# A change to a kernel

A Trainium2 kernel in raw Bass. Each change is traced through the code before it is run; then its result is given, and at the end why.

## The inputs

From the reference program:

~~~python
kernel_name = 'mk_vit_tower_d2_tok_img256_r4_dd1f3c'
~~~

The reference program's inputs, by name, type and shape:

~~~text
x: float32 [8, 3, 128, 128]
L0_tok_conv_w: float32 [64, 3, 16, 16]
L0_tok_conv_b: float32 [64]
L0_tok_ln_w: float32 [64]
L0_tok_ln_b: float32 [64]
L0_tok_qkv_w: float32 [192, 64]
L0_tok_qkv_b: float32 [192]
L0_tok_proj_w: float32 [64, 64]
L0_tok_proj_b: float32 [64]
L0_tok_ff_w1: float32 [256, 64]
L0_tok_ff_b1: float32 [256]
L0_tok_ff_w2: float32 [64, 256]
L0_tok_ff_b2: float32 [64]
L0_attn_Wq: float32 [64, 64]
L0_attn_bq: float32 [64]
L0_attn_Wk: float32 [64, 64]
L0_attn_bk: float32 [64]
L0_attn_Wv: float32 [64, 64]
L0_attn_bv: float32 [64]
L0_ffn_ln1_w: float32 [64]
L0_ffn_ln2_w: float32 [64]
L0_ffn_wq: float32 [64, 64]
L0_ffn_wk: float32 [32, 64]
L0_ffn_wv: float32 [32, 64]
L0_ffn_wo: float32 [64, 64]
L0_ffn_router_w: float32 [8, 64]
L0_ffn_w1: float32 [8, 170, 64]
L0_ffn_w2: float32 [8, 64, 170]
L0_ffn_w3: float32 [8, 170, 64]
L1_attn_Wqkv: float32 [192, 64]
L1_attn_ln1_g: float32 [64]
L1_attn_ln1_b: float32 [64]
L1_attn_W1: float32 [64, 64]
L1_attn_b1: float32 [64]
L1_attn_W2: float32 [64, 64]
L1_attn_b2: float32 [64]
L1_attn_ln2_g: float32 [64]
L1_attn_ln2_b: float32 [64]
L1_ffn_gate_w: float32 [64, 8]
L1_ffn_gate_b: float32 [8]
L1_ffn_w1: float32 [8, 64, 256]
L1_ffn_b1: float32 [8, 256]
L1_ffn_w2: float32 [8, 256, 64]
L1_ffn_b2: float32 [8, 64]
~~~

## The kernel

This version passes the check below. Parts that the changes do not touch are left out, as marked.

~~~python
from contextlib import ExitStack
import numpy as np
import concourse.bass as bass
from concourse import mybir
F32 = mybir.dt.float32
F32R = mybir.dt.float32r
BF16 = mybir.dt.bfloat16
U32 = mybir.dt.uint32
ALU = mybir.AluOpType
ACT = mybir.ActivationFunctionType
AX_X = mybir.AxisListType.X
P = 128
B, D, N = 8, 64, 64
T = B * N
NC = T // P
KC = 3 * 16 * 16 // P
HF = 256
NE = 8
HID = int(8 / 3 * D)
HC = -(-NE * HID // P)
HALF = T // 2
CAP = -(-5 * T // (4 * NE))
NEG = -1e30
COMB_DVE = (1, 2, 3, 4, 5, 7)
NORMS = ["emb", "pre_attn", "pre_ffn", "rms", "pre_l1", "l1a", "l1b", "pre_moe"]
KEEP_CLOCK = {
    ("in_conv", 0): (24, 1),
}
RING = 5
LEAD = 3
LAG = 3
PAT_PARTS = [slice(0, 2), slice(2, 4), slice(4, KC)]
FLOAT_MAX = float(np.finfo(np.float32).max)
INF_TO = 1e4
def layout(parts):
    at, n = {}, 0
    for name, width in parts:
        at[name] = (n, n + width)
        n += width
    return at, n
ROWS, ROWS_N = layout([("ln_w", D), ("ln_b", D), ("pe", D), ("ff_b2", D), ("ln1_g", D), ("ln1_b", D),
                       ("ln2_g", D), ("ln2_b", D)])
COLS, COLS_N = layout([("conv_b", 1), ("ff_b2", 1), ("ln1_w", 1), ("ln2_w", 1), ("moe_b1", 2 * NE)])
# ... lines 44 to 47 left out
CON, CON_N = layout([("ident", P), ("mask8", 8), ("vmask8", D), ("mask4", 4), ("vmask4", D), ("cos", N),
                     ("sin", N), ("causal", N), ("pair", P), ("bm", 72), ("iota8", NE), ("slots", CAP),
                     ("slotid", 1), ("expert", NE)])
def vit_tower(nc: bass.Bass, pat, wconv, rows, cols, w65, w64, ff2, f13, fw2, m1, m2, mb2, con, sel, tri, out):
    with ExitStack() as ctx:
        def sb(name, shape, dt=F32):
            return ctx.enter_context(nc.sbuf_tensor(name, shape, dt))
        def sem(name):
            return ctx.enter_context(nc.semaphore(name))
        ps = ctx.enter_context(nc.psum_tensor("ps", [P, 8, 512], F32))
# ... lines 58 to 61 left out
        ff2_s = sb("ff2_s", [P, 2, D])
        fw2s = sb("fw2s", [P, HC, 2, D], F32R)
        m2_s = sb("m2_s", [P, NE, 2, D])
        mb2_s = sb("mb2_s", [CAP, NE, D])
# ... lines 66 to 68 left out
        def row(name):
            return rows_s[:, ROWS[name][0]:ROWS[name][1]]
        def col(name, n=P):
            return cols_s[0:n, COLS[name][0]:COLS[name][1]]
        def w5(name):
            return w65_s[:, W65[name][0]:W65[name][1]]
        def w4(name):
            return w64_s[:, W64[name][0]:W64[name][1]]
        def con_(name, n=P):
            return con_s[0:n, CON[name][0]:CON[name][1]]
        ident = con_("ident")
        idle = sb("idle", [P, 512], BF16)
        spare = sb("spare", [1, 2])
        f13h = sb("f13h", [P, 2, HC * P], F32R)
        f13l = sb("f13l", [P, 2, HC * P], F32R)
        m1h = sb("m1h", [P, NE, 2 * P], F32R)
        m1l = sb("m1l", [P, NE, 2 * P], F32R)
        lnb_pe = sb("lnb_pe", [P, D])
        mhalf = sb("mhalf", [P, 2 * NC])
        def stats_tiles(name):
            return sb(name + "_st", [P, NC, 6]), sb(name + "_mv", [P, NC, 2]), sb(name + "_ve", [P, NC, 2]), \
                sb(name + "_rs", [P, NC, 2])
        ln = {k: stats_tiles(k) for k in NORMS}
        yn = sb("yn", [P, NC, D])
        h0 = sb("h0", [P, NC, D])
        mx8 = sb("mx8", [P, NC, 8])
        ri8 = sb("ri8", [P, NC, 4, 2])
# ... lines 96 to 115 left out
        fl = sb("fl", [P, NC, 2, D])
        flT = sb("flT", [P, T])
        fs = sb("fs", [P, T], F32R)
        top8 = sb("top8", [P, NC, 8])
# ... lines 120 to 144 left out
        lsu1 = sb("lsu1", [P, NC])
        prob = sb("prob", [P, NC])
        oh1 = sb("oh1", [P, NC, 8])
        oh1b = sb("oh1b", [P, NC, 8], BF16)
        code = sb("code", [P, NC])
        with ExitStack() as first_stages:
            def early(name, shape, dt=F32):
                return first_stages.enter_context(nc.sbuf_tensor(name, shape, dt))
            pat_s = early("pat_s", [P, KC, T])
            wconv_s = early("wconv_s", [P, KC, D])
            conv_f = early("conv_f", [D, T])
            g0 = early("g0", [P, 2, T])
            k8x = early("k8x", [P, NC, 8, N])
            s8 = early("s8", [P, NC, 8, N])
# ... lines 159 to 163 left out
            tri_f = early("tri_f", [P, 2, P])
            fw2_s = early("fw2_s", [P, HC, D])
            f13_s = early("f13_s", [P, 2, HC * P])
            m1_s = early("m1_s", [P, NE, 2 * P])
            rope = early("rope", [P, 2, NC, 2, N])
            aqk = early("aqk", [D, 2, T])
            sa = early("sa", [P, NC, P])
            paT = early("paT", [P, NC, P])
            h0T = early("h0T", [D + 1, T])
            fT = early("fT", [D + 1, T])
            o8T = early("o8T", [D + 1, T])
            o4T = early("o4T", [D, T])
            r3T = early("r3T", [D, T])
            k4x, s4, pT4 = k8x[:, :, 0:4, :], s8[:, :, 0:4, :], pT8[:, :, 0:2, :]
        x1T = sb("x1T", [D + 1, T])
        g5 = sb("g5", [D + 1, T])
        x7T = sb("x7T", [D + 1, T])
        v1 = sb("v1", [P, NC, 2, 72])
        h4a = sb("h4a", [P, NC, D])
        x5T = sb("x5T", [D, T])
        eq = sb("eq", [D, T])
        rq = sb("rq", [D, T])
        phq = sb("phq", [D, T])
        ek = sb("ek", [P, NC, D])
        rk = sb("rk", [P, NC, D])
        phk = sb("phk", [P, NC, D])
        t5 = sb("t5", [P, NC, D])
        y5 = sb("y5", [P, NC, D])
        yn5 = sb("yn5", [P, NC, D])
        x1 = sb("x1", [P, NC, D])
        y6 = sb("y6", [P, NC, D])
        yn6 = sb("yn6", [P, NC, D])
        h4b = sb("h4b", [P, NC, D])
        kv = sb("kv", [D, B, 72])
        x7 = sb("x7", [P, NC, D])
        x7s = sb("x7s", [P, NC, 2, D], F32R)
        posn = sb("posn", [P, NC, 8])
        codt = sb("codt", [P, NC, 8])
        keep = sb("keep", [P, NC, 8])
        with ExitStack() as first_experts:
            def moe(name, shape, dt=F32):
                return first_experts.enter_context(nc.sbuf_tensor(name, shape, dt))
            asil = moe("asil", [P, 2, T])
            hgb = moe("hgb", [P, RING, T])
            hgs = moe("hgs", [P, RING, 2, T], F32R)
            moeT = moe("moeT", [P, T])
        disp = sb("disp", [P, NC, NE, CAP], F32R)
        bufT = sb("bufT", [P, NE, CAP], F32R)
        codb = sb("codb", [CAP, T])
        combT = sb("combT", [CAP, NE, T], F32R)
        hid = sb("hid", [P, NE, 2, CAP])
        ybf = sb("ybf", [CAP, NE, D])
        ybs = sb("ybs", [CAP, NE, 2, D], F32R)
        ylow = sb("ylow", [P, NC, D])
        y7 = sb("y7", [P, NC, D])
        finite = sb("finite", [P, NC, D], U32)
        above = sb("above", [P, NC, D])
        below = sb("below", [P, NC, D])
        ynum = sb("ynum", [P, NC, D])
        h6 = sb("h6", [P, NC, D])
        in_conv, in_pat, in_small, in_w, in_big = sem("in_conv"), [sem("in_pat%d" % n) for n in range(len(PAT_PARTS))], \
            sem("in_small"), sem("in_w"), sem("in_big")
        out_stored = sem("out_stored")
        dve_step, act_step, pool_step = sem("dve_step"), sem("act_step"), sem("pool_step")
        S = {}
        for name in """k8_copy q8_copy pT8_act flT hid_dve combT_pool prob ylow idle late_setup hgh hgl setup mconst conv_ps conv_f conv_t h0 h0_ps h0T ff1a_ps g0
            ff2a_ps fT qk8_ps v8_ps k8 k8x v8 s8_ps s8 p8 pT8_ps pT8 o8_ps o8 o8T_ps o8T proj_ps h1 h1T_ps
            h1T ff1b_ps g1 ff2b_ps h2 n2 n2T_ps n2T aqk_ps av_ps aqk av sa_ps sa pa paT_ps paT oa_ps h3 r3
            r3T_ps r3T q4_ps k4_ps v4_ps q4bd k4x v4 s4_ps s4 p4 pT4_ps pT4 o4_ps o4 o4T_ps o4T wo_ps x4 fl
            flT_ps fs rt_ps lse lexp gpart gT_ps gT split a_ps b_ps gc_ps asil sb hgb moe_ps moeT moeTb_ps h4
            x5 x5T_ps x5T lq_ps lkv_ps eq ek phq phk kv_ps kv t5_ps y5 x1 x1T_ps x1T l1h_ps g5 l1y_ps y6 x7
            x7T_ps x7T g_ps lse1 lex1 oh1b cum_ps disp bufT_ps bufT code cod_ps codb combT hid_ps hid y_ps
            ybs comb_ps h6 variance rstd""".split():
            S[name] = sem(name)
        block = ctx.enter_context(nc.Block())
        def norm_count(name, h):
            return 2 * NORMS.index(name) + h + 1
        def half(h):
            return slice(h * HALF, (h + 1) * HALF)
        def chunks(h):
            return slice(2 * h, 2 * h + 2)
        def tok(c):
            return slice(c * P, (c + 1) * P)
        def bank(h, i):
            return ps[:, 4 * h + i, :]
        @block.sync
        def _(sp):
            sp.dma_start(wconv_s[:], wconv).then_inc(in_conv, 16)
            sp.dma_start(cols_s[:], cols).then_inc(in_conv, 16)
            for n, at in enumerate(PAT_PARTS):
                sp.dma_start(pat_s[:, at], pat[:, at]).then_inc(in_pat[n], 16)
            sp.dma_start(con_s[:], con).then_inc(in_small, 16)
            sp.dma_start(rows_s[:], rows).then_inc(in_small, 16)
            sp.dma_start(w65_s[:], w65).then_inc(in_w, 16)
            sp.dma_start(ff2_s[:], ff2).then_inc(in_w, 16)
            sp.dma_start(w64_s[:], w64).then_inc(in_w, 16)
            sp.dma_start(f13_s[:], f13).then_inc(in_big, 16)
            sp.dma_start(m1_s[:], m1).then_inc(in_big, 16)
            sp.dma_start(fw2_s[:], fw2).then_inc(in_big, 16)
            sp.dma_start(sel_f[:], sel).then_inc(in_big, 16)
            sp.dma_start(m2_s[:], m2).then_inc(in_big, 16)
            sp.dma_start(mb2_s[:], mb2).then_inc(in_big, 16)
            sp.dma_start(tri_f[:], tri).then_inc(in_big, 16)
            for h in range(2):
                sp.wait_ge(S["h6"], h + 1)
                sp.dma_start(out.rearrange("(c p) d -> p c d", p=P)[:, chunks(h)], h6[:, chunks(h)]).then_inc(
                    out_stored, 16)
            sp.wait_ge(out_stored, 32)
        @block.gpsimd
        def _(pool):
            pool.memset(mhalf[:], -0.5).then_inc(S["mconst"], 1)
            pool.memset(q_bd[:], 0.0)
            pool.memset(q4_bd[:], 0.0).then_inc(S["setup"], 1)
            def rsqrt(name, n):
                for h in range(2):
                    pool.wait_ge(S["variance"], norm_count(name, h))
                    ve, rs = ln[name][2], ln[name][3]
                    pool.tensor_tensor(rs[:, chunks(h), 0:n], ve[:, chunks(h), 0:n],
                                       mhalf[:, 0:2 * n].rearrange("p (c n) -> p c n", n=n),
                                       ALU.pow).then_inc(S["rstd"], 1)
            pool.wait_ge(S["mconst"], 1)
            rsqrt("emb", 1)
            pool.wait_ge(in_big, 16 * 7)
            pool.tensor_copy(sel_s[:], sel_f[:])
            pool.tensor_copy(tri_s[:], tri_f[:]).then_inc(S["split"], 1)
            pool.wait_ge(S["split"], 3)
            for j in range(2):
                pool.tensor_tensor(f13l[:, j], f13_s[:, j], f13h[:, j], ALU.subtract)
            pool.tensor_tensor(fw2s[:, :, 1], fw2_s[:], fw2s[:, :, 0], ALU.subtract)
            pool.tensor_tensor(m1l[:], m1_s[:], m1h[:], ALU.subtract).then_inc(S["split"], 1)
            rsqrt("pre_attn", 1)
            rsqrt("pre_ffn", 2)
            rsqrt("rms", 1)
            for i in range(HC):
                pool.wait_ge(S["hgh"], i + 1)
                if i >= RING:
                    pool.wait_ge(S["moe_ps"], i - RING + 1)
                pool.tensor_tensor(hgs[:, i % RING, 1], hgb[:, i % RING], hgs[:, i % RING, 0],
                                   ALU.subtract).then_inc(S["hgl"], 1)
            pool.memset(v1[:], 0.0).then_inc(S["late_setup"], 1)
            for n, tile in enumerate((x1T, g5, x7T)):
                pool.wait_ge(S["late_setup"], n + 1)
                pool.memset(tile[D:D + 1, :], 1.0).then_inc(S["late_setup"], 1)
            pool.wait_ge(S["late_setup"], 4)
            rsqrt("pre_l1", 1)
            rsqrt("l1a", 1)
            rsqrt("l1b", 1)
            rsqrt("pre_moe", 1)
            pool.wait_ge(S["codb"], 1)
            for e in range(NE):
                if e not in COMB_DVE:
                    pool.tensor_scalar(combT[:, e], codb[:], con_("slotid", CAP), float(128 * e), ALU.subtract,
                                       ALU.is_equal).then_inc(S["combT_pool"], 1)
        @block.vector
        def _(dve):
            steps = [0]
            def link(ins):
                steps[0] += 1
                ins.then_inc(dve_step, 1)
                dve.wait_ge(dve_step, steps[0])
            def stats(name, src, h, eps):
                st, mv_, ve, _ = ln[name]
                for c in range(2 * h, 2 * h + 2):
                    last = dve.bn_stats(st[:, c, :], src[:, c - 2 * h, :])
                link(last)
                for c in range(2 * h, 2 * h + 2):
                    last = dve.bn_aggr(mv_[:, c, :], st[:, c, :])
                link(last)
                dve.tensor_scalar(ve[:, chunks(h), 0:1], mv_[:, chunks(h), 1:2], eps, None,
                                  ALU.add).then_inc(S["variance"], 1)
            def mean(name, c):
                return ln[name][1][:, c, 0:1]
            def rstd(name, c, i=0):
                return ln[name][3][:, c, i:i + 1]
            dve.memset(spare[:], 0.0)
            dve.memset(idle[:], 0.0).then_inc(S["idle"], 1)
            for tile in (h0T, fT, o8T):
                dve.memset(tile[D:D + 1, :], 1.0)
            dve.memset(v8[:, :, :, 16:18], 0.0)
            link(dve.memset(v4[:, :, :, 32:34], 0.0))
            for i in range(2):
                dve.memset(v8[i * N:(i + 1) * N, :, :, 16 + i:17 + i], 1.0)
                last = dve.memset(v4[i * N:(i + 1) * N, :, :, 32 + i:33 + i], 1.0)
            last.then_inc(S["setup"], 1)
            dve.wait_ge(in_small, 32)
            link(dve.tensor_tensor(lnb_pe[:], row("ln_b"), row("pe"), ALU.add))
            for h in range(2):
                dve.wait_ge(S["conv_t"], h + 1)
                stats("emb", bank(h, 1)[:, 0:P].rearrange("p (c d) -> p c d", c=2), h, 1e-5)
            for h in range(2):
                dve.wait_ge(S["rstd"], norm_count("emb", h))
                for c in range(2 * h, 2 * h + 2):
                    src = bank(h, 1)[:, (c % 2) * D:(c % 2 + 1) * D]
# ... lines 357 to 359 left out
                for c in range(2 * h, 2 * h + 2):
                    last = dve.scalar_tensor_tensor(h0[:, c, :], yn[:, c, :], rstd("emb", c), lnb_pe[:], ALU.mult,
                                                    ALU.add)
                last.then_inc(S["h0"], 1)
            dve.wait_ge(S["setup"], 2)
            for h in range(2):
                dve.wait_ge(S["k8_copy"], h + 1)
                dve.tensor_tensor(k8x[:, chunks(h)],
                                  k8[:, chunks(h), :].unsqueeze(2).to_broadcast([P, 2, 8, N]),
# ... lines 369 to 393 left out
            for h in range(2):
                dve.wait_ge(S["proj_ps"], h + 1)
                dve.tensor_tensor(h1[:, chunks(h)], bank(h, 1)[:, 0:P].rearrange("p (c d) -> p c d", c=2),
                                  h0[:, chunks(h)], ALU.add).then_inc(S["h1"], 1)
            for h in range(2):
                dve.wait_ge(S["h1"], h + 1)
# ... lines 400 to 523 left out
            for h in range(2):
                dve.wait_ge(S["flT_ps"], h + 1)
                dve.tensor_scalar(flT[:, half(h)], bank(h, 0)[:, 0:HALF], col("ln2_w"), None, ALU.mult).then_inc(
                    S["flT"], 1)
            for h in range(2):
                dve.wait_ge(S["flT"], h + 1)
                link(dve.tensor_copy(fs[:, half(h)], flT[:, half(h)]))
                dve.tensor_tensor(fs[D:P, half(h)], flT[D:P, half(h)], fs[D:P, half(h)],
                                  ALU.subtract).then_inc(S["fs"], 1)
            dve.wait_ge(S["rt_ps"], 1)
# ... lines 534 to 555 left out
            def product(i):
                dve.wait_ge(S["asil"], i + 1)
                dve.wait_ge(S["b_ps"], i + 1)
                if i >= RING:
                    dve.wait_ge(S["hgl"], i - RING + 1)
                dve.tensor_tensor(hgb[:, i % RING], asil[:, i % 2], ps[:, (3, 7)[i % 2], :],
                                  ALU.mult).then_inc(S["sb"], 1)
# ... lines 563 to 579 left out
            for h in range(2):
# ... lines 581 to 584 left out
                last.then_inc(S["x5"], 1)
            dve.wait_ge(S["late_setup"], 1)
            for i in range(2):
                last = dve.memset(v1[i * N:(i + 1) * N, :, i, D:72], 1.0)
            link(last)
            for h in range(2):
# ... lines 591 to 593 left out
                for i in range(2):
                    rr = slice(i * N, (i + 1) * N)
                    dve.tensor_copy(v1[rr, chunks(h), i, 0:D], src[rr, :, 1, :])
                dve.scalar_tensor_tensor(phk[:, chunks(h)], ek[:, chunks(h)], 1.0, rk[:, chunks(h)], ALU.min,
                                         ALU.add).then_inc(S["phk"], 1)
# ... lines 599 to 687 left out
            link(dve.tensor_reduce(lsu1[:], lex1[:], AX_X, ALU.add))
            dve.reciprocal(prob[:], lsu1[:]).then_inc(S["prob"], 1)
            dve.wait_ge(S["cod_ps"], 1)
            dve.tensor_copy(codb[:], ps[0:CAP, 3, :]).then_inc(S["codb"], 1)
            dve.wait_ge(S["codb"], 1)
            def slot_columns(eng, e):
                return eng.tensor_scalar(combT[:, e], codb[:], con_("slotid", CAP), float(128 * e), ALU.subtract,
                                         ALU.is_equal)
            def hidden(e):
                dve.wait_ge(S["hid_ps"], e + 1)
                k = COLS["moe_b1"][0] + 2 * e + 1
                dve.tensor_scalar(hid[:, e, 1], ps[:, (2, 6)[e % 2], 0:CAP], cols_s[:, k:k + 1], 0.0, ALU.add,
                                  ALU.max).then_inc(S["hid_dve"], 1)
            for e in range(NE):
                hidden(e)
# ... lines 703 to 711 left out
            for h in range(2):
                cs = chunks(h)
                dve.wait_ge(S["ylow"], h + 1)
                for c in range(2):
                    last = dve.scalar_tensor_tensor(y7[:, 2 * h + c], ps[:, (1, 7)[h], c * P:c * P + D],
                                                    prob[:, 2 * h + c:2 * h + c + 1], ylow[:, 2 * h + c], ALU.mult,
                                                    ALU.add)
                link(last)
                dve.tensor_scalar(finite[:, cs], y7[:, cs], 0.0, 0.0, ALU.mult, ALU.is_equal)
                dve.tensor_scalar(above[:, cs], y7[:, cs], FLOAT_MAX, INF_TO, ALU.is_gt, ALU.mult)
                link(dve.tensor_scalar(below[:, cs], y7[:, cs], -FLOAT_MAX, -INF_TO, ALU.is_lt, ALU.mult))
                link(dve.tensor_tensor(ynum[:, cs], above[:, cs], below[:, cs], ALU.add))
                link(dve.copy_predicated(ynum[:, cs], finite[:, cs], y7[:, cs]))
                dve.tensor_tensor(h6[:, cs], ynum[:, cs], h5[:, cs], ALU.add).then_inc(S["h6"], 1)
        @block.scalar
        def _(act):
            def evac(dst, src, ready, n, done, bias=None):
                act.wait_ge(S[ready], n)
                if bias is None:
                    act.activation(dst, src, ACT.Copy).then_inc(S[done], 1)
                else:
                    act.activation(dst, src, ACT.Identity, bias=bias).then_inc(S[done], 1)
            def load_table(func):
                act.activation(spare[:, 1:2], spare[:, 0:1], func).then_inc(act_step, 1)
                loads[0] += 1
                act.wait_ge(act_step, loads[0])
            loads = [0]
            act.wait_ge(S["idle"], 1)
            load_table(ACT.Gelu_apprx_tanh)
            act.wait_ge(in_conv, 32)
            for h in range(2):
                evac(conv_f[:, half(h)], bank(h, 0)[0:D, 0:HALF], "conv_ps", h + 1, "conv_f", col("conv_b", D))
            for h in range(2):
                evac(h0T[0:D, half(h)], bank(h, 2)[0:D, 0:HALF], "h0_ps", h + 1, "h0T")
            for h in range(2):
                act.wait_ge(S["ff1a_ps"], h + 1)
                act.activation(g0[:, :, half(h)], bank(h, 3).rearrange("p (j t) -> p j t", j=2),
                               ACT.Gelu_apprx_tanh).then_inc(S["g0"], 1)
            load_table(ACT.Exp)
            for h in range(2):
                evac(fT[0:D, half(h)], bank(h, 0)[0:D, 0:HALF], "ff2a_ps", h + 1, "fT", col("ff_b2", D))
            act.wait_ge(S["setup"], 2)
            for h in range(2):
                act.wait_ge(S["qk8_ps"], h + 1)
                pq = bank(h, 1).rearrange("p (w c i t) -> p w c i t", w=2, c=2, i=2)
                for w, dst in ((1, lambda rr, i: k8[rr, chunks(h), :]),
                               (0, lambda rr, i: q_bd[rr, chunks(h), i * N:(i + 1) * N])):
                    for i in range(2):
                        rr = slice(i * D, (i + 1) * D)
                        last = act.activation(dst(rr, i), pq[rr, w, :, i, :], ACT.Copy)
                    last.then_inc(S["k8_copy" if w else "q8_copy"], 1)
            act.wait_ge(in_big, 16 * 7)
            for j in range(2):
                last = act.activation(f13h[:, j], f13_s[:, j], ACT.Copy)
            last.then_inc(S["split"], 1)
            act.activation(fw2s[:, :, 0], fw2_s[:], ACT.Copy)
            act.activation(m1h[:], m1_s[:], ACT.Copy).then_inc(S["split"], 1)
            for c in range(NC):
                act.wait_ge(S["s8"], c + 1)
                act.activation(s8[:, c], s8[:, c], ACT.Exp).then_inc(S["p8"], 1)
            for c in range(1, NC, 2):
                evac(pT8[:, c], bank(c // 2, 2).rearrange("p (g t) -> p g t", g=4), "pT8_ps", c + 1, "pT8_act")
            load_table(ACT.Gelu_apprx_tanh)
            for h in range(2):
                evac(o8T[0:D, half(h)], bank(h, 0)[0:D, 0:HALF], "o8T_ps", h + 1, "o8T")
            for h in range(2):
                evac(h0T[0:D, half(h)], bank(h, 2)[0:D, 0:HALF], "h1T_ps", h + 1, "h1T")
            for h in range(2):
                act.wait_ge(S["ff1b_ps"], h + 1)
                act.activation(g0[:, :, half(h)], bank(h, 3).rearrange("p (j t) -> p j t", j=2),
                               ACT.Gelu_apprx_tanh).then_inc(S["g1"], 1)
            load_table(ACT.Exp)
            for h in range(2):
                evac(fT[0:D, half(h)], bank(h, 1)[0:D, 0:HALF], "n2T_ps", h + 1, "n2T")
            for h in range(2):
                evac(aqk[:, :, half(h)], bank(h, 2)[0:D, :].rearrange("p (w t) -> p w t", w=2), "aqk_ps", h + 1, "aqk")
            for h in range(2):
                act.wait_ge(S["sa"], h + 1)
                for c in range(2 * h, 2 * h + 2):
                    act.activation(sa[:, c], sa[:, c], ACT.Exp, bias=nmx[:, c:c + 1],
                                   accum_out=suma[:, c:c + 1]).then_inc(S["pa"], 1)
            for h in range(2):
                act.wait_ge(S["r3T_ps"], h + 1)
                act.activation(r3T[:, half(h)], bank(h, 3)[0:D, 0:HALF], ACT.Copy,
                               scale=col("ln1_w", D)).then_inc(S["r3T"], 1)
            for c in range(NC):
                act.wait_ge(S["s4"], c + 1)
                act.activation(s4[:, c], s4[:, c], ACT.Exp).then_inc(S["p4"], 1)
            for h in range(2):
                evac(pT4[:, chunks(h)], bank(h, 0).rearrange("p (c g t) -> p c g t", c=2, g=2), "pT4_ps", h + 1, "pT4")
            for h in range(2):
                evac(o4T[:, half(h)], bank(h, 2)[0:D, 0:HALF], "o4T_ps", h + 1, "o4T")
            act.wait_ge(S["lse"], 1)
            act.activation(lexp[:], lse[:], ACT.Exp).then_inc(S["lexp"], 1)
            load_table(ACT.Silu)
            def silu(i):
                act.wait_ge(S["a_ps"], i + 1)
                if i >= 2:
                    act.wait_ge(S["sb"], i - 1)
                act.activation(asil[:, i % 2], ps[:, (0, 4)[i % 2], :], ACT.Silu).then_inc(S["asil"], 1)
            def first_part(i):
                act.wait_ge(S["hgb"], i + 1)
                if i >= RING:
                    act.wait_ge(S["moe_ps"], i - RING + 1)
                act.activation(hgs[:, i % RING, 0], hgb[:, i % RING], ACT.Copy).then_inc(S["hgh"], 1)
            silu(0)
            silu(1)
            for h in range(2):
                evac(gT[:, half(h)], bank(h, 2)[0:2 * NE, 0:HALF], "gT_ps", h + 1, "gT")
            for i in range(2, LEAD):
                silu(i)
            for i in range(HC):
# ... lines 824 to 828 left out
            for h in range(2):
                act.activation(moeT[:, half(h)], ps[:, 6, half(h)], ACT.Copy).then_inc(S["moeT"], 1)
            for h in range(2):
                evac(x5T[:, half(h)], bank(h, 3)[0:D, 0:HALF], "x5T_ps", h + 1, "x5T")
# ... lines 833 to 841 left out
            for h in range(2):
                evac(x1T[0:D, half(h)], bank(h, 0)[0:D, 0:HALF], "x1T_ps", h + 1, "x1T")
            for h in range(2):
                act.wait_ge(S["l1h_ps"], h + 1)
                act.activation(g5[0:D, half(h)], bank(h, 1)[0:D, 0:HALF], ACT.Gelu).then_inc(S["g5"], 1)
            load_table(ACT.Exp)
            for h in range(2):
                evac(x7T[0:D, half(h)], bank(h, 3)[0:D, 0:HALF], "x7T_ps", h + 1, "x7T")
            for h in range(2):
                act.wait_ge(S["lse1"], h + 1)
                act.activation(lex1[:, chunks(h)], lse1[:, chunks(h)], ACT.Exp).then_inc(S["lex1"], 1)
            for i in range(2):
                act.wait_ge(S["bufT_ps"], i + 1)
                act.activation(bufT[:, 4 * i:4 * i + 4], ps[:, (2, 6)[i], 0:4 * CAP].rearrange("p (e s) -> p e s", e=4),
                               ACT.Copy).then_inc(S["bufT"], 1)
            for e in range(NE):
                act.wait_ge(S["hid_ps"], e + 1)
                k = COLS["moe_b1"][0] + 2 * e
                act.activation(hid[:, e, 0], ps[:, (0, 4)[e % 2], 0:CAP], ACT.Relu,
                               bias=cols_s[:, k:k + 1]).then_inc(S["hid"], 1)
            act.wait_ge(S["prob"], 1)
            for h in range(2):
                act.wait_ge(S["comb_ps"], h + 1)
                for c in range(2):
                    last = act.activation(ylow[:, 2 * h + c], ps[:, (1, 7)[h], c * P + D:(c + 1) * P], ACT.Copy,
                                          scale=prob[:, 2 * h + c:2 * h + c + 1])
                last.then_inc(S["ylow"], 1)
        @block.tensor
        def _(pe):
            def flip(dst, src, n=P):
                return pe.transpose(dst, src, con_s[0:n, 0:n])
            def keep_clock(awaited, i):
                n, b = KEEP_CLOCK.get((awaited, i), (0, 0))
                for _ in range(n):
                    pe.matmul(ps[:, b, 0:HALF], idle[:, 0:P], idle[:, 0:HALF], start=True, stop=True)
            pe.wait_ge(S["idle"], 1)
            keep_clock("in_conv", 0)
            pe.wait_ge(in_conv, 32)
            for n, at in enumerate(PAT_PARTS):
                pe.wait_ge(in_pat[n], 16)
                for h in range(2):
# ... lines 883 to 885 left out
                    if at.stop == KC:
                        last.then_inc(S["conv_ps"], 1)
            keep_clock("in_small", 0)
            pe.wait_ge(in_small, 32)
            for h in range(2):
                keep_clock("conv_f", h)
                pe.wait_ge(S["conv_f"], h + 1)
                for c in range(2):
                    last = flip(bank(h, 1)[:, c * D:(c + 1) * D], conv_f[:, tok(2 * h + c)], D)
                last.then_inc(S["conv_t"], 1)
            def rows_to_features(h, b, src, ready, done, need=None):
                keep_clock(ready, h)
                pe.wait_ge(S[ready], need if need else h + 1)
                for c in range(2):
                    last = flip(bank(h, b)[0:D, tok(c)], src[:, 2 * h + c, :])
                last.then_inc(S[done], 1)
            for h in range(2):
                rows_to_features(h, 2, h0, "h0", "h0_ps")
            keep_clock("in_w", 0)
            pe.wait_ge(in_w, 48)
            pe.wait_ge(S["setup"], 2)
            def ff1(h, src, ready, done):
                keep_clock(ready, h)
                pe.wait_ge(S[ready], h + 1)
                for j in range(2):
                    last = pe.matmul(bank(h, 3)[:, j * HALF:(j + 1) * HALF], w5("ff1")[:, j * P:(j + 1) * P],
                                     src[:, half(h)], start=True, stop=True)
                last.then_inc(S[done], 1)
            for h in range(2):
                ff1(h, h0T, "h0T", "ff1a_ps")
            for h in range(2):
                keep_clock("g0", h)
                pe.wait_ge(S["g0"], h + 1)
                for j in range(2):
                    last = pe.matmul(bank(h, 0)[0:D, 0:HALF], ff2_s[:, j, :], g0[:, j, half(h)],
                                     start=(j == 0), stop=(j == 1))
                last.then_inc(S["ff2a_ps"], 1)
# ... lines 923 to 934 left out
            for c in range(NC):
                keep_clock("k8x", c)
                pe.wait_ge(S["k8x"], c // 2 + 1)
                pe.wait_ge(S["q8_copy"], c // 2 + 1)
                pe.matmul(bank(c // 2, (3, 0)[c % 2]), q_bd[:, c, :], k8x[:, c].rearrange("p g k -> p (g k)"),
                          start=True, stop=True).then_inc(S["s8_ps"], 1)
# ... lines 941 to 950 left out
            for c in range(NC):
                keep_clock("pT8", c)
                pe.wait_ge(S["pT8_act"] if c % 2 else S["pT8"], c // 2 + 1)
                pe.wait_ge(S["v8"], c // 2 + 1)
                pe.wait_ge(S["s8"], min(NC, 2 * (c // 2) + 2))
# ... lines 956 to 972 left out
            for h in range(2):
                ff1(h, h0T, "h1T", "ff1b_ps")
            for h in range(2):
                keep_clock("g1", h)
                pe.wait_ge(S["g1"], h + 1)
                for c in range(2):
                    for j in range(2):
                        last = pe.matmul(bank(h, 0)[:, c * D:(c + 1) * D], g0[:, j, tok(2 * h + c)], ff2_s[:, j, :],
                                         start=(j == 0), stop=(j == 1))
                last.then_inc(S["ff2b_ps"], 1)
# ... lines 983 to 1017 left out
            for h in range(2):
                keep_clock("r3T", h)
                pe.wait_ge(S["r3T"], h + 1)
                for w, (a, b, done) in enumerate((("fq", "fqr", "q4_ps"), ("fk", "fkr", "k4_ps"))):
                    pe.matmul(bank(h, w)[:, 0:HALF], w4(a), r3T[:, half(h)], start=True, stop=True)
                    pe.matmul(bank(h, w)[:, HALF:T], w4(b), r3T[:, half(h)], start=True,
# ... lines 1024 to 1027 left out
                        last = pe.matmul(bank(h, 2)[i * N:(i + 1) * N, b * D:(b + 1) * D], r3T[:, t0:t0 + N],
                                         w4("fv"), start=True, stop=True)
                last.then_inc(S["v4_ps"], 1)
            for c in range(NC):
                keep_clock("k4x", c)
                pe.wait_ge(S["k4x"], c // 2 + 1)
                pe.matmul(bank(c // 2, 3)[:, (c % 2) * 256:(c % 2 + 1) * 256], q4_bd[:, c, :],
                          k4x[:, c].rearrange("p g k -> p (g k)"), start=True, stop=True).then_inc(S["s4_ps"], 1)
            for h in range(2):
                for c in range(2 * h, 2 * h + 2):
                    keep_clock("p4", c)
                    pe.wait_ge(S["p4"], c + 1)
                    for g in range(2):
                        at = (c % 2) * 256 + g * P
                        last = flip(bank(h, 0)[:, at:at + P],
                                    s4[:, c].rearrange("p g k -> p (g k)")[:, g * P:(g + 1) * P])
                last.then_inc(S["pT4_ps"], 1)
            for c in range(NC):
                keep_clock("pT4", c)
                pe.wait_ge(S["pT4"], c // 2 + 1)
                pe.wait_ge(S["v4"], c // 2 + 1)
                for i in range(2):
                    for g in range(2):
                        at = (c % 2) * 68 + g * 34
                        last = pe.matmul(bank(c // 2, 1)[i * N:(i + 1) * N, at:at + 34],
                                         pT4[:, c, g, i * N:(i + 1) * N], v4[:, 2 * c + i, g, :], start=True, stop=True)
                last.then_inc(S["o4_ps"], 1)
            for h in range(2):
                rows_to_features(h, 2, o4, "o4", "o4T_ps", 2 * h + 2)
            for h in range(2):
                keep_clock("o4T", h)
                pe.wait_ge(S["o4T"], h + 1)
                for c in range(2):
                    last = pe.matmul(bank(h, 3)[:, c * D:(c + 1) * D], o4T[:, tok(2 * h + c)], w4("fo"),
                                     start=True, stop=True)
                last.then_inc(S["wo_ps"], 1)
            for h in range(2):
                keep_clock("fl", h)
                pe.wait_ge(S["fl"], h + 1)
                for c in range(2):
                    last = flip(bank(h, 0)[:, tok(c)], fl[:, 2 * h + c].rearrange("p w d -> p (w d)"))
                last.then_inc(S["flT_ps"], 1)
            keep_clock("fs", 0)
            pe.wait_ge(S["flT"], 2)
            for c in range(NC):
                last = pe.matmul(ps[:, 1, c * NE:(c + 1) * NE], flT[0:D, tok(c)], w4("router"), start=True, stop=True)
            last.then_inc(S["rt_ps"], 1)
            pe.wait_ge(S["fs"], 2)
            keep_clock("split", 0)
            pe.wait_ge(S["split"], 4)
            def up(i):
                if i >= 2:
                    pe.wait_ge(S["asil"], i - 1)
                    pe.wait_ge(S["sb"], i - 1)
                for j, b, done in ((0, (0, 4)[i % 2], "a_ps"), (1, (3, 7)[i % 2], "b_ps")):
                    pe.matmul(ps[:, b, :], f13h[:, j, i * P:(i + 1) * P], fs[:], start=True, stop=False)
                    pe.matmul(ps[:, b, :], f13l[:, j, i * P:(i + 1) * P], fs[:], start=False,
                              stop=True).then_inc(S[done], 1)
            def gates(i):
                if i >= 2:
                    pe.wait_ge(S["hgb"], i - 1)
                pe.matmul(ps[:, (1, 5)[i % 2], :], sel_s[:, i * P:(i + 1) * P], gT[:], start=True,
                          stop=True).then_inc(S["gc_ps"], 1)
            up(0)
            up(1)
            keep_clock("gpart", 0)
            pe.wait_ge(S["gpart"], 1)
            for h in range(2):
                for c in range(2):
                    last = flip(bank(h, 2)[0:2 * NE, tok(c)],
                                gpart[:, 2 * h + c].rearrange("p w e -> p (w e)").bitcast(F32))
                last.then_inc(S["gT_ps"], 1)
            keep_clock("gT", 0)
            pe.wait_ge(S["gT"], 2)
            def down(i):
                pe.wait_ge(S["hgl"], i + 1)
                both = fw2s[:, i].rearrange("p w d -> p (w d)")
                pe.matmul(ps[:, 6, :], both, hgs[:, i % RING, 0], start=(i == 0), stop=False)
                pe.matmul(ps[:, 6, :], both, hgs[:, i % RING, 1], start=False,
                          stop=(i == HC - 1)).then_inc(S["moe_ps"], 1)
            for i in range(2, LEAD):
                up(i)
            for i in range(HC + LAG):
                if i < HC:
                    gates(i)
                if i + LEAD < HC:
                    up(i + LEAD)
                if i >= LAG:
                    down(i - LAG)
            for h in range(2):
                keep_clock("moeT", h)
                pe.wait_ge(S["moeT"], h + 1)
                for c in range(2):
                    last = flip(bank(h, 1)[:, tok(c)], moeT[:, tok(2 * h + c)])
                last.then_inc(S["moeTb_ps"], 1)
            for h in range(2):
                rows_to_features(h, 3, x5, "x5", "x5T_ps")
            for h in range(2):
                keep_clock("x5T", h)
# ... lines 1127 to 1133 left out
            for h in range(2):
                keep_clock("phk", h)
                pe.wait_ge(S["phk"], h + 1)
                for c in range(2):
                    last = pe.matmul(bank(h, 2)[0:D, c * 144:(c + 1) * 144], phk[:, 2 * h + c, :],
                                     v1[:, 2 * h + c].rearrange("p i d -> p (i d)"), start=True, stop=True)
                last.then_inc(S["kv_ps"], 1)
            for h in range(2):
# ... lines 1142 to 1148 left out
                last.then_inc(S["t5_ps"], 1)
            keep_clock("late_setup", 0)
            pe.wait_ge(S["late_setup"], 4)
            for h in range(2):
                rows_to_features(h, 0, x1, "x1", "x1T_ps")
            for h in range(2):
                keep_clock("x1T", h)
                pe.wait_ge(S["x1T"], h + 1)
                pe.matmul(bank(h, 1)[0:D, 0:HALF], w5("l1w1"), x1T[:, half(h)], start=True,
                          stop=True).then_inc(S["l1h_ps"], 1)
            for h in range(2):
                keep_clock("g5", h)
                pe.wait_ge(S["g5"], h + 1)
                for c in range(2):
                    last = pe.matmul(bank(h, 2)[:, c * D:(c + 1) * D], g5[:, tok(2 * h + c)], w5("l1w2"),
                                     start=True, stop=True)
                last.then_inc(S["l1y_ps"], 1)
            for h in range(2):
                rows_to_features(h, 3, x7, "x7", "x7T_ps")
            for h in range(2):
                keep_clock("x7T", h)
                pe.wait_ge(S["x7T"], h + 1)
                for c in range(2):
                    last = pe.matmul(bank(h, 0)[:, c * NE:(c + 1) * NE], x7T[:, tok(2 * h + c)], w5("gate"),
                                     start=True, stop=True)
                last.then_inc(S["g_ps"], 1)
# ... lines 1175 to 1198 left out
            def outputs(e):
                pe.wait_ge(S["hid"], e + 1)
                pe.wait_ge(S["hid_dve"], e + 1)
                for j in range(2):
                    last = pe.matmul(ps[0:CAP, (5, 3)[e // 4], (e % 4) * D:(e % 4 + 1) * D], hid[:, e, j],
                                     m2_s[:, e, j, :], start=(j == 0), stop=(j == 1))
                if e % 4 == 3:
                    last.then_inc(S["y_ps"], 1)
            for e in range(NE):
                keep_clock("bufT", e)
                pe.wait_ge(S["bufT"], 2 if e else 1)
                if e >= 2:
                    keep_clock("hid", e)
                    pe.wait_ge(S["hid"], e - 1)
                    pe.wait_ge(S["hid_dve"], e - 1)
                for j in range(2):
                    dst = ps[:, ((0, 4), (2, 6))[j][e % 2], 0:CAP]
                    pe.matmul(dst, m1h[:, e, j * P:(j + 1) * P], bufT[:, e], start=True, stop=False)
                    last = pe.matmul(dst, m1l[:, e, j * P:(j + 1) * P], bufT[:, e], start=False, stop=True)
                last.then_inc(S["hid_ps"], 1)
# ... lines 1219 to 1223 left out
            pe.wait_ge(S["combT"], len(COMB_DVE))
            pe.wait_ge(S["combT_pool"], NE - len(COMB_DVE))
            pe.wait_ge(S["ybs"], 2)
            for h in range(2):
# ... lines 1228 to 1232 left out
def constants():
    f = np.float32
    con = np.zeros((P, CON_N), f)
    def put(name, a):
        a = np.asarray(a, f)
        con[:a.shape[0], CON[name][0]:CON[name][1]] = a
# ... lines 1239 to 1257 left out
    put("iota8", np.tile(np.arange(NE), (P, 1)))
    put("slots", np.tile(np.arange(1, CAP + 1), (P, 1)))
    put("slotid", np.arange(1, P + 1)[:, None])
    put("expert", np.tile(128 * np.arange(NE) + 0, (P, 1)))
    expert = np.minimum(np.arange(HC * P) // HID, NE - 1)
    sel = np.tile(expert[None] == np.arange(NE)[:, None], (2, 1)).astype(f)
# ... lines 1264 to 1268 left out
    return con, sel, tri, np.tile(pe, (2, 1))
def kernel(**inputs):
# ... lines 1271 to 1277 left out
    def bcast(v):
        return np.broadcast_to(v[None], (P, D))
# ... lines 1280 to 1282 left out
    cols = np.concatenate([np.tile(a["L0_tok_conv_b"], 2)[:, None], np.tile(a["L0_tok_ff_b2"], 2)[:, None],
                           np.tile(a["L0_ffn_ln1_w"], 2)[:, None], np.tile(a["L0_ffn_ln2_w"], 2)[:, None],
                           a["L1_ffn_b1"].reshape(NE * 2, P).T], 1)
    def with_bias(w, b):
        return np.concatenate([w, b[None]], 0)
# ... lines 1288 to 1307 left out
    def stacked(w):
        w = np.pad(w.reshape(NE * HID, D).T, ((0, 0), (0, pad)))
        return np.concatenate([w, w], 0)
# ... lines 1311 to 1313 left out
    m1 = np.tile(a["L1_ffn_w1"].transpose(1, 0, 2), (2, 1, 1))
# ... lines 1315 to 1320 left out
    for name, v in sent.items():
        v = np.ascontiguousarray(v)
        arrays[f"in_{name}"] = v
        args[name] = nc.dram_tensor(f"in_{name}", v.shape, mybir.dt.from_np(v.dtype), kind="ExternalInput").ap()
    args["out"] = nc.dram_tensor("out_0", (T, D), F32, kind="ExternalOutput").ap()
# ... lines 1326 to 1329 left out
~~~

## The check

Each version is built for the chip and then run in the instruction-level simulator with its race detector on. The run must end, and the outputs must be finite and agree with the reference within bounds. A version can fail by a data race, a semaphore race, a deadlock, NaN or inf, wrong values, a read of memory that it has not written, or a refusal by the build. The simulator fills memory that was never written with NaN and refuses most reads of bytes that still belong to an earlier tile.

## Change 1, to the kernel above

~~~diff
--- before.py
+++ after.py
@@ -226,7 +226,7 @@
         out_stored = sem("out_stored")
         dve_step, act_step, pool_step = sem("dve_step"), sem("act_step"), sem("pool_step")
         S = {}
-        for name in """k8_copy q8_copy pT8_act flT hid_dve combT_pool prob ylow idle late_setup hgh hgl setup mconst conv_ps conv_f conv_t h0 h0_ps h0T ff1a_ps g0
+        for name in """split_down k8_copy q8_copy pT8_act flT hid_dve combT_pool prob ylow idle late_setup hgh hgl setup mconst conv_ps conv_f conv_t h0 h0_ps h0T ff1a_ps g0
             ff2a_ps fT qk8_ps v8_ps k8 k8x v8 s8_ps s8 p8 pT8_ps pT8 o8_ps o8 o8T_ps o8T proj_ps h1 h1T_ps
             h1T ff1b_ps g1 ff2b_ps h2 n2 n2T_ps n2T aqk_ps av_ps aqk av sa_ps sa pa paT_ps paT oa_ps h3 r3
             r3T_ps r3T q4_ps k4_ps v4_ps q4bd k4x v4 s4_ps s4 p4 pT4_ps pT4 o4_ps o4 o4T_ps o4T wo_ps x4 fl
@@ -286,25 +286,26 @@
             pool.wait_ge(in_big, 16 * 7)
             pool.tensor_copy(sel_s[:], sel_f[:])
             pool.tensor_copy(tri_s[:], tri_f[:]).then_inc(S["split"], 1)
-            pool.wait_ge(S["split"], 3)
+            pool.wait_ge(S["split"], 2)
             for j in range(2):
                 pool.tensor_tensor(f13l[:, j], f13_s[:, j], f13h[:, j], ALU.subtract)
+            pool.wait_ge(S["split_down"], 1)
             pool.tensor_tensor(fw2s[:, :, 1], fw2_s[:], fw2s[:, :, 0], ALU.subtract)
             pool.tensor_tensor(m1l[:], m1_s[:], m1h[:], ALU.subtract).then_inc(S["split"], 1)
             rsqrt("pre_attn", 1)
             rsqrt("pre_ffn", 2)
             rsqrt("rms", 1)
+            pool.memset(v1[:], 0.0).then_inc(S["late_setup"], 1)
+            for n, tile in enumerate((x1T, g5, x7T)):
+                pool.wait_ge(S["late_setup"], n + 1)
+                pool.memset(tile[D:D + 1, :], 1.0).then_inc(S["late_setup"], 1)
+            pool.wait_ge(S["late_setup"], 4)
             for i in range(HC):
                 pool.wait_ge(S["hgh"], i + 1)
                 if i >= RING:
                     pool.wait_ge(S["moe_ps"], i - RING + 1)
                 pool.tensor_tensor(hgs[:, i % RING, 1], hgb[:, i % RING], hgs[:, i % RING, 0],
                                    ALU.subtract).then_inc(S["hgl"], 1)
-            pool.memset(v1[:], 0.0).then_inc(S["late_setup"], 1)
-            for n, tile in enumerate((x1T, g5, x7T)):
-                pool.wait_ge(S["late_setup"], n + 1)
-                pool.memset(tile[D:D + 1, :], 1.0).then_inc(S["late_setup"], 1)
-            pool.wait_ge(S["late_setup"], 4)
             rsqrt("pre_l1", 1)
             rsqrt("l1a", 1)
             rsqrt("l1b", 1)
@@ -764,13 +765,13 @@
             for j in range(2):
                 last = act.activation(f13h[:, j], f13_s[:, j], ACT.Copy)
             last.then_inc(S["split"], 1)
-            act.activation(fw2s[:, :, 0], fw2_s[:], ACT.Copy)
-            act.activation(m1h[:], m1_s[:], ACT.Copy).then_inc(S["split"], 1)
             for c in range(NC):
                 act.wait_ge(S["s8"], c + 1)
                 act.activation(s8[:, c], s8[:, c], ACT.Exp).then_inc(S["p8"], 1)
             for c in range(1, NC, 2):
                 evac(pT8[:, c], bank(c // 2, 2).rearrange("p (g t) -> p g t", g=4), "pT8_ps", c + 1, "pT8_act")
+            act.activation(fw2s[:, :, 0], fw2_s[:], ACT.Copy)
+            act.activation(m1h[:], m1_s[:], ACT.Copy).then_inc(S["split_down"], 1)
             load_table(ACT.Gelu_apprx_tanh)
             for h in range(2):
                 evac(o8T[0:D, half(h)], bank(h, 0)[0:D, 0:HALF], "o8T_ps", h + 1, "o8T")
@@ -1074,7 +1075,7 @@
             last.then_inc(S["rt_ps"], 1)
             pe.wait_ge(S["fs"], 2)
             keep_clock("split", 0)
-            pe.wait_ge(S["split"], 4)
+            pe.wait_ge(S["split"], 3)
             def up(i):
                 if i >= 2:
                     pe.wait_ge(S["asil"], i - 1)
~~~

### Trace

1. Hunks in order.
- (a) Adds the semaphore `split_down`.
- (b) Pool: the wait on `split` drops from 3 to 2, and a wait `split_down >= 1` goes before the `fw2s` low part. The memsets of `v1`, `x1T`, `g5` and `x7T`, with their `late_setup` waits, move from after the HC loop to before it.
- (c) ACT: the copies `fw2s[:, :, 0]` and `m1h` move behind the s8 Exp loop and the `pT8` evacuations. `m1h` now increments `split_down`.
- (d) PE: the wait on `split` drops from 4 to 3.

2. Semaphore space. The `S` list holds about 165 names, plus roughly a dozen others. One more stays below the 256 on the core, of which some are reserved.

3. Counts on `split`. Increments: Pool's `tri_s` copy (1), ACT's second `f13h` copy (1), Pool's `m1l` (1), total 3. Can Pool's `wait_ge(S["split"], 2)` be met another way? The third increment comes from Pool itself after that wait, so 2 means `tri_s` and `f13h` only. ACT is strict FIFO, so `f13h[:, 0]` precedes the incrementing `f13h[:, 1]`. PE's 3 needs every increment, so the value is unambiguous.

4. `split_down` has one increment, on `m1h`, with `fw2s[:, :, 0]` just ahead of it in ACT's FIFO. Pool waits for 1, then reads `fw2s[:, :, 0]` and `m1h`. Both reads are covered.

5. Does PE still have `fw2s`, `m1h` and `m1l` ordered? `split >= 3` includes Pool's `m1l`, which follows the `split_down` wait. Thus the ACT copies reach PE through Pool. Pool's `fw2s[:, :, 1]` and `f13l` precede `m1l`, and each core works on its own partitions; completion of `m1l` on all cores implies the earlier shares are finished. `up(0)` and `down(0)` are both after that wait.

6. Is there a cycle from the later ACT copies? Pool blocks at `split_down` until ACT passes `s8 >= 1..4` and `pT8_ps >= 2, 4`. Before that, Pool has supplied `setup`, `mconst` and `rstd` for `emb` (counts 1, 2). After `m1l`, the next Pool product is `rstd` for `pre_attn`, counts 3 and 4. The first attention uses `k8x`, `q_bd` and `s8`, then `proj_ps`, `h1`, `ff1b` and `ff2b`; `pre_attn` comes with `n2` after those. ACT's `k8_copy`/`q8_copy` precede the moved code. Lines 369 to 393 are left out, but no printed producer of `s8` or `pT8` waits on Pool here. ACT's copies themselves wait on nothing, so `o8T` follows later. No cycle shows.

7. Lifetimes of the later-read sources: `fw2_s` and `m1_s` are early tensors. Could a late tile overwrite them first? The large late writes (`asil`, `hgb`, `hgs`) begin after `a_ps`, which follows PE's `split >= 3`, hence both ACT's and Pool's reads. The remaining printed late tiles are written after the expert stage, except the moved memsets.

8. Moved memsets alias early storage. Tiles after `first_stages` closes begin with `x1T`, `g5`, `x7T` (2048 bytes each), then `v1` (4*2*72*4 = 2304): 8448 bytes per partition. `pat_s`, first in the early stack, is 6*512*4 = 12288 bytes. So all four lie inside `pat_s`. Who uses `pat_s`? The three input DMAs, awaited by PE through `in_pat[n]`, and the convolution (lines 883 to 885 left out). Pool reaches the memsets after `rsqrt("rms", 1)`, counts 5 and 6 of `variance`, in fact norm_count 7 and 8 since `rms` has index 3. That corrects the count: `emb` 1-2, `pre_attn` 3-4, `pre_ffn` 5-6, `rms` 7-8. Even the first, `emb`, followed `conv_t`, which followed `conv_ps` on both halves. The old reads are finished, and `wconv_s` onward is untouched.

9. `late_setup` sequence: `v1` gives 1; waits 1, 2, 3 precede `x1T`, `g5`, `x7T`; final value 4. DVE's wait for 1 covers the whole `v1` memset before its ones. PE waits 4. ACT writes rows 0:64 while Pool wrote row 64, disjoint.

10. What ordering did the old position lend? `late_setup >= 1` formerly implied all `hgl`. Tiles over `hgb`/`hgs`, such as `disp`, come later; each `down(i)` waits `hgl >= i+1`, and `moeT` and everything after follow the last `moe_ps`. So Pool's last read at i = HC-1 (11 chunks, i = 10) is still ordered. Ring waits: i = 5 needs `moe_ps >= 1`, unchanged.

11. Weighing: the riskiest access is the early `v1`/`x1T` memset over old `pat_s` bytes; Pool's `variance` wait, behind `conv_t`, closes it. The `split_down` wait closes the moved copies. No fault is found, and a pass is expected, with small doubt from omitted lines.

Verdict before the run: it passes the check (chance of passing: 94 in 100).

### Result

The version passed the check.

## Why change 1 passed

A near version failed with a semaphore race:

~~~text
SemaphoreRace: Activation (I-902) increments semaphore 200:split from 2 to 3 and is not ordered after Pool (I-88)'s wait for it >= 2, which can be met by Pool (I-86) (incremented it to 1) and also by this update: on hardware the wait may pass after either.
~~~

From that version to this one:

~~~diff
--- before.py
+++ after.py
@@ -227,5 +227,5 @@
         dve_step, act_step, pool_step = sem("dve_step"), sem("act_step"), sem("pool_step")
         S = {}
-        for name in """k8_copy q8_copy pT8_act flT hid_dve combT_pool prob ylow idle late_setup hgh hgl setup mconst conv_ps conv_f conv_t h0 h0_ps h0T ff1a_ps g0
+        for name in """split_down k8_copy q8_copy pT8_act flT hid_dve combT_pool prob ylow idle late_setup hgh hgl setup mconst conv_ps conv_f conv_t h0 h0_ps h0T ff1a_ps g0
             ff2a_ps fT qk8_ps v8_ps k8 k8x v8 s8_ps s8 p8 pT8_ps pT8 o8_ps o8 o8T_ps o8T proj_ps h1 h1T_ps
             h1T ff1b_ps g1 ff2b_ps h2 n2 n2T_ps n2T aqk_ps av_ps aqk av sa_ps sa pa paT_ps paT oa_ps h3 r3
@@ -290,5 +290,5 @@
             for j in range(2):
                 pool.tensor_tensor(f13l[:, j], f13_s[:, j], f13h[:, j], ALU.subtract)
-            pool.wait_ge(S["split"], 3)
+            pool.wait_ge(S["split_down"], 1)
             pool.tensor_tensor(fw2s[:, :, 1], fw2_s[:], fw2s[:, :, 0], ALU.subtract)
             pool.tensor_tensor(m1l[:], m1_s[:], m1h[:], ALU.subtract).then_inc(S["split"], 1)
@@ -772,5 +772,5 @@
                 evac(pT8[:, c], bank(c // 2, 2).rearrange("p (g t) -> p g t", g=4), "pT8_ps", c + 1, "pT8_act")
             act.activation(fw2s[:, :, 0], fw2_s[:], ACT.Copy)
-            act.activation(m1h[:], m1_s[:], ACT.Copy).then_inc(S["split"], 1)
+            act.activation(m1h[:], m1_s[:], ACT.Copy).then_inc(S["split_down"], 1)
             load_table(ACT.Gelu_apprx_tanh)
             for h in range(2):
@@ -1076,5 +1076,5 @@
             pe.wait_ge(S["fs"], 2)
             keep_clock("split", 0)
-            pe.wait_ge(S["split"], 4)
+            pe.wait_ge(S["split"], 3)
             def up(i):
                 if i >= 2:
~~~

The easiest place to break is Pool's early `pool.wait_ge(S["split"], 2)`. It must stand for the `tri_s` copy and the second `f13h` copy. In this version the only other increment of `split` is Pool's own `m1l`, issued after that wait, so no later foreign increment can meet it. `fw2s[:, :, 0]` and `m1h` are reported on `split_down`, whose single increment Pool awaits before reading either. PE's `split >= 3` needs `tri_s`, `f13h` and `m1l`; through `m1l` it also covers the two delayed ACT copies.

In the near version `m1h` also incremented `split`. The message shows Activation (I-902) taking it from 2 to 3, not ordered after Pool's wait for 2, which that update could also meet beside Pool (I-86). I-902 is likely the `m1h` copy. The deciding rule fits the message: an increment that a wait does not count, and that could meet it in place of one that it counts, must be ordered after the wait or after the increments that the wait counts, and here `m1h` is ordered neither after the wait nor after Pool's `tri_s` copy. The original kernel waited for 3, all the increments before Pool's own, so none was left over. ScalarE's queue is strict FIFO by the skill page, so `f13h` would precede `m1h` on a chip; harm there was not run.

The moved memsets reuse `pat_s` bytes. Pool reaches them behind `variance` counts that follow `conv_t` and thus the convolution.

The trace in hindsight. The forecast was right. Steps 3 and 4 decided it: three increments on `split`, the third issued by Pool after its wait for 2, and one increment on `split_down`. Step 2 is false: "about 165 names" should be 143 before the change and 144 after. With 11 other printed semaphores that is 155. Step 8 gave "counts 5 and 6" for `rms` and corrected it to 7 and 8 itself. Steps 6, 7 and 8 rested partly on left-out lines: the attention code, the full early layout with the writers of some late tiles, and the convolution's matmuls. The pass settles those doubts for the simulator only.

To carry over. When part of a group of increments is delayed and a wait's threshold is lowered, check that no remaining increment from another engine can still meet the lower wait; here a semaphore of its own for the delayed part keeps the count unambiguous.
